# A change to a kernel

A Trainium2 kernel in Tile. Each change is traced through the code before it is run; then its result is given, and at the end why.

## The inputs

From the reference program:

~~~python
kernel_name = 'mk_macaron_d1_jaxref_r8_9a9d88'
~~~

The reference program's inputs, by name, type and shape:

~~~text
L0_attn_X: float32 [16, 256, 256]
L0_attn_Wq: float32 [256, 512]
L0_attn_Wk: float32 [256, 256]
L0_attn_Wv: float32 [256, 256]
L0_attn_Wo: float32 [512, 256]
L0_ffn_w_norm: float32 [256]
L0_ffn_w_router: float32 [256, 32]
L0_ffn_w_gate: float32 [32, 256, 176]
L0_ffn_w_up: float32 [32, 256, 176]
L0_ffn_w_down: float32 [32, 176, 256]
L0_ffn_sw_gate: float32 [256, 704]
L0_ffn_sw_up: float32 [256, 704]
L0_ffn_sw_down: float32 [704, 256]
L0_ffn_w_shared_gate: float32 [256, 1]
~~~

## The kernel

This version passes the check below.

~~~python
from contextlib import ExitStack
import numpy as np
import concourse.bass as bass
import concourse.tile as tile
from concourse import mybir
from concourse._compat import with_exitstack
F32 = mybir.dt.float32
BF16 = mybir.dt.bfloat16
I32 = mybir.dt.int32
AF = mybir.ActivationFunctionType
ALU = mybir.AluOpType
AX = mybir.AxisListType
PSUM = bass.MemoryType.PSUM
DRAM = bass.MemoryType.DRAM
P = 128
NB, T, C = 16, 256, 256
NTOK = NB * T
NT = NTOK // P
GT = 4
NG = NT // GT
GW = GT * P
NH, NKV, HD = 16, 8, 32
E, TOPK, F = 32, 4, 176
FR = 64
FE = F - FR
FS = 704
FC = [(0, 128), (128, 128), (256, 128), (384, 128), (512, 128), (640, FR)]
CAP = 128
LN_EPS = 1e-5
RMS_EPS = 1e-6
SOFTCAP = 50.0
QK_SCALE = 256.0 ** -0.5
TINY = float(np.finfo(np.float32).tiny)
XW = C + E
ET = mybir.EngineType
ROUTE_FILL, SLOT_FILL, FIRST_FILL, EXPERT_FILL, SUM_FILL, PROJECT_FILL = 3.0, 1.7, 6.0, (2.05, 2.3), 17.0, 1.5
LAST_FILL = 8.0
MASK_FILL, ROW_FILL = 4.0, 3.2
WARM = (9, 3)
AHEAD = 3
SPARE, FIRST_SPARE, LAST_SPARE = 4.0, 2.6, 6.0
_COLS = {}
_n = 0
for _name, _w in [("ident", P), ("cos", T), ("sin", T), ("triu", P), ("iota", CAP),
                  ("ustrict", P), ("last", P), ("block", P // NT), ("slot", 1), ("spare", 1), ("base", 1)]:
    _COLS[_name] = (_n, _w)
    _n += _w
NCONST = _n
def _constants():
    k = np.zeros((P, NCONST), np.float32)
    def put(name, value):
        o, w = _COLS[name]
        k[: value.shape[0], o : o + w] = value
    put("ident", np.eye(P))
    inv = (1.0 / np.float32(10000.0) ** (np.arange(0, HD, 2).astype(np.float32) / np.float32(HD))).astype(np.float32)
    freqs = np.arange(T, dtype=np.float32)[:, None] * inv[None, :]
    emb = np.concatenate([freqs, freqs], -1)
    put("cos", np.tile(np.cos(emb).T, (P // HD, 1)))
    sign = np.where(np.arange(HD) < HD // 2, -1.0, 1.0)
    put("sin", np.tile(np.sin(emb).T * sign[:, None], (P // HD, 1)))
    put("triu", np.triu(np.ones((P, P))))
    put("iota", np.tile(np.arange(CAP) + 0.5, (P, 1)))
    p = np.arange(P)[:, None]
    blocks = np.kron(np.eye(P // NT), np.ones((NT, NT)))
    put("ustrict", blocks * np.triu(np.ones((P, P)), 1))
    put("last", np.tile(p % NT == NT - 1, (1, P)))
    put("block", p // NT == np.arange(P // NT))
    put("slot", p + 0.5)
    put("spare", p + NTOK - P)
    put("base", p % NT * P)
    return k
@with_exitstack
def macaron_kernel(ctx: ExitStack, tc: tile.TileContext, X, Wq, Wk, Wv, Wo, w_norm, w_router, w_gate, w_up,
                   w_down, sw_gate, sw_up, sw_down, w_shared_gate, consts, out):
    nc = tc.nc
    xf = X.rearrange("b t c -> (b t) c")
    of = out.rearrange("b t c -> (b t) c")
    ctx.enter_context(tc.manual_schedule(engines={ET.PE}))
    cpool = ctx.enter_context(tc.tile_pool(name="consts", bufs=1))
    dram = ctx.enter_context(tc.tile_pool(name="dram", bufs=1, space=DRAM))
    stat = ctx.enter_context(tc.tile_pool(name="stat", bufs=3))
    rows = ctx.enter_context(tc.tile_pool(name="rows", bufs=2))
    big = ctx.enter_context(tc.tile_pool(name="big", bufs=2, space=PSUM))
    ps1 = ctx.enter_context(tc.tile_pool(name="ps1", bufs=2, space=PSUM))
    kc = cpool.tile([P, NCONST], F32, name="kc")
    x = cpool.tile([P, NT, C], F32, name="x")
    def load_x(g, parts=1):
        for i in range(g * GT, (g + 1) * GT, GT // parts):
            j = i + GT // parts
            nc.sync.dma_start(x[:, i:j, :], xf[i * P : j * P, :].rearrange("(t p) c -> p t c", p=P))
    load_x(0, 2)
    nc.sync.dma_start(kc[:, 0:P], consts[:, 0:P])
    def const(name, parts=P):
        o, w = _COLS[name]
        return kc[:parts, o : o + w]
    ident = const("ident")
    cosb = const("cos").unsqueeze(1).to_broadcast([P, 2, T])
    sinb = const("sin").unsqueeze(1).to_broadcast([P, 2, T])
    slot = const("slot")
    zero = cpool.tile([P, XW], F32, name="zero")
    nc.gpsimd.memset(zero, 0.0)
    power = cpool.tile([P, GT], F32, name="power")
    nc.gpsimd.memset(power, -0.5)
    wnorm = cpool.tile([P, 2], F32, name="wnorm")
    nc.sync.dma_start(wnorm, w_norm.rearrange("(c p) -> p c", p=P))
    wr = cpool.tile([P, 2, E + 1], F32, name="wr")
    nc.sync.dma_start(wr[:, :, 0:E], w_router.rearrange("(c p) e -> p c e", p=P))
    nc.sync.dma_start(wr[:, :, E : E + 1], w_shared_gate.rearrange("(c p) e -> p c e", p=P))
    sw = cpool.tile([P, 2, 2 * FS], F32, name="sw")
    swv = [w.rearrange("(c p) f -> p c f", p=P) for w in (sw_gate, sw_up)]
    f0 = FC[-1][0]
    for s in range(2):
        nc.sync.dma_start(sw[:, :, s * f0 : (s + 1) * f0], swv[s][:, :, 0:f0])
        nc.sync.dma_start(sw[:, :, 2 * f0 + s * FR : 2 * f0 + (s + 1) * FR], swv[s][:, :, f0:FS])
    load_x(1)
    swd = cpool.tile([P, len(FC), C], F32, name="swd")
    nc.sync.dma_start(swd[:, 0:5, :], sw_down[0:640, :].rearrange("(c p) d -> p c d", p=P))
    nc.gpsimd.memset(swd[FR:P, 5, :], 0.0)
    nc.sync.dma_start(swd[0:FR, 5, :], sw_down[640:FS, :])
    for g in range(2, NG):
        load_x(g)
    nc.sync.dma_start(kc[:, P:], consts[:, P:])
    triu = cpool.tile([P, P], BF16, name="triu")
    nc.vector.tensor_copy(triu, const("triu"))
    wq = cpool.tile([P, 2, 2, 2, P], F32, name="wq")
    wk = cpool.tile([P, 2, C], F32, name="wk")
    wv = cpool.tile([P, 2, C], F32, name="wv")
    wo = cpool.tile([P, 2, 2, C], F32, name="wo")
    def load_attention():
        for c in range(2):
            for m in range(2):
                for s in range(2):
                    tc.keep_in_program_order(nc.sync.dma_start(
                        wq[:, c, m, s].rearrange("p (i d) -> p i d", d=HD),
                        Wq[c * P : (c + 1) * P, m * 256 : (m + 1) * 256]
                        .rearrange("p (i s d) -> p s i d", s=2, d=HD)[:, s],
                    ))
        for w, given in ((wk, Wk), (wv, Wv)):
            tc.keep_in_program_order(nc.sync.dma_start(w, given.rearrange("(c p) d -> p c d", p=P)))
        for m in range(2):
            for i in range(4):
                tc.keep_in_program_order(nc.sync.dma_start(
                    wo[HD * i : HD * (i + 1), m],
                    Wo.rearrange("(m i s d) c -> m i d s c", m=2, i=4, s=2)[m, i],
                ))
    ones = cpool.tile([P, HD], F32, name="ones")
    nc.gpsimd.memset(ones, 1.0)
    def warm(count):
        pw = ps1.tile([P, C], F32, tag="aux", name="pw")
        for _ in range(count):
            nc.tensor.matmul(pw, lhsT=zero[:, 0:P], rhs=zero[:, 0:C], start=True, stop=True)
    warm(WARM[0])
    xnT = cpool.tile([P, 2, NTOK], F32, name="xnT")
    mask = cpool.tile([P, E, NT], BF16, name="mask")
    gate = cpool.tile([P, NT], F32, name="gate")
    xtab, acc = [], []
    for n in range(2):
        xt_ = dram.tile([NTOK + CAP, XW], F32, name=f"xtab{n}")
        nc.sync.dma_start(xt_[NTOK:, :], zero)
        xtab.append(xt_)
        acc.append(dram.tile([NTOK + CAP, C], F32, name=f"acc{n}"))
    def clear(n):
        r = (NTOK + CAP) // P
        tc.keep_in_program_order(
            nc.sync.dma_start(
                acc[n].rearrange("(p r) d -> p r d", r=r), zero[:, 0:C].unsqueeze(1).to_broadcast([P, r, C])
            )
        )
    def moments(g):
        mv = stat.tile([P, GT, 2], F32, name="mv", bufs=5)
        for t in range(GT):
            st = stat.tile([P, 6], F32, name="st")
            nc.vector.bn_stats(st, x[:, g * GT + t, :])
            nc.vector.bn_aggr(mv[:, t, :], st)
        return mv
    def root(name, mv, scale, add):
        s = stat.tile([P, GT], F32, name=name, bufs=5)
        nc.gpsimd.tensor_scalar(s, mv[:, :, 1], scale, add, ALU.mult, ALU.add)
        nc.gpsimd.tensor_tensor(s, s, power, ALU.pow)
        return s
    def route(n, g, rows):
        mv = moments(g)
        s2 = root("s2", mv, 1.0 + RMS_EPS, RMS_EPS * LN_EPS)
        s1 = root("s1", mv, 1.0, LN_EPS)
        xa = stat.tile([P, GT], F32, name="xa", bufs=5)
        nc.gpsimd.tensor_scalar(xa, s1, 0.5, 1.0, ALU.mult, ALU.add)
        xb = stat.tile([P, GT], F32, name="xb", bufs=5)
        nc.gpsimd.tensor_mul(xb, s1, mv[:, :, 0])
        nc.gpsimd.tensor_scalar_mul(xb, xb, -0.5)
        yield 0.0
        xr = rows.tile([P, GT, XW], F32, name="xr", bufs=2 if n else 3)
        for t in range(GT):
            i = g * GT + t
            nc.vector.tensor_scalar(
                xr[:, t, 0:C], x[:, i, :], mv[:, t, 0:1], s2[:, t : t + 1], ALU.subtract, ALU.mult
            )
        yield 0.0
        def mixed():
            for t in range(GT):
                i = g * GT + t
                nc.scalar.activation(
                    x[:, i, :], x[:, i, :], AF.Identity, bias=xb[:, t : t + 1], scale=xa[:, t : t + 1]
                )
        for h in range(GT // 2):
            pt = ps1.tile([P, 2, 2, P], F32, tag="mm", name="pt")
            for j in range(2):
                t = 2 * h + j
                for c in range(2):
                    nc.tensor.transpose(pt[:, c, j, :], xr[:, t, c * P : (c + 1) * P], ident)
            i0 = (g * GT + 2 * h) * P
            for c in range(2):
                nc.scalar.activation(
                    xnT[:, c, i0 : i0 + 2 * P], pt[:, c].rearrange("p j t -> p (j t)"), AF.Identity,
                    scale=wnorm[:, c : c + 1],
                )
            yield 0.5
            if h == 0:
                if n or g:
                    mixed()
                yield 0.0
        pl = ps1.tile([P, GT, E + 1], F32, tag="mm", name="pl")
        for t in range(GT):
            i = g * GT + t
            for c in range(2):
                nc.tensor.matmul(
                    pl[:, t, :], lhsT=xnT[:, c, i * P : (i + 1) * P], rhs=wr[:, c, :], start=(c == 0), stop=(c == 1)
                )
        lg = stat.tile([P, GT, E + 1], F32, name="lg", bufs=2)
        nc.vector.tensor_copy(lg, pl)
        nc.vector.tensor_copy(gate[:, g * GT : (g + 1) * GT], lg[:, :, E])
        mx = stat.tile([P, GT, 1], F32, name="mx")
        nc.vector.tensor_reduce(mx[:, :, 0], lg[:, :, 0:E], AX.X, ALU.max)
        ex = stat.tile([P, GT, E], F32, name="ex", bufs=2)
        nc.vector.tensor_sub(ex, lg[:, :, 0:E], mx.to_broadcast([P, GT, E]))
        yield 1.9
        nc.scalar.activation(ex, ex, AF.Exp)
        if n == 0 and g == 0:
            mixed()
        yield 0.0
        tot = stat.tile([P, GT, 1], F32, name="tot")
        nc.vector.tensor_reduce(tot[:, :, 0], ex, AX.X, ALU.add)
        nc.vector.reciprocal(tot, tot)
        pr = stat.tile([P, GT, E + 4], F32, name="pr", bufs=1)
        nc.vector.memset(pr[:, :, E : E + 4], -1.0)
        nc.vector.tensor_mul(ex, ex, tot.to_broadcast([P, GT, E]))
        nc.vector.scalar_tensor_tensor(pr[:, :, 0:E], ex, TINY, ex, ALU.is_ge, ALU.mult)
        nc.gpsimd.tensor_copy(xr[:, :, C:XW], pr[:, :, 0:E])
        nc.sync.dma_start(xtab[n][g * GW : (g + 1) * GW, :].rearrange("(t p) c -> p t c", p=P), xr)
        top = stat.tile([P, GT, 8], F32, name="top")
        hit = stat.tile([P, GT, E + 4], F32, name="hit", bufs=1)
        for t in range(GT):
            nc.vector.max(top[:, t, :], pr[:, t, 0:E])
        nc.vector.memset(top[:, :, TOPK:8], -1.0)
        for t in range(GT):
            nc.vector.match_replace(hit[:, t, :], top[:, t, :], pr[:, t, :], 2.0)
        nc.vector.tensor_single_scalar(
            mask[:, :, g * GT : (g + 1) * GT], hit[:, :, 0:E].rearrange("p t e -> p e t"), 1.5, ALU.is_gt
        )
        yield 0.0
    def slots(pool, idx, q):
        EG, NI = 8, P // NT
        NB_ = EG // NI
        iota = const("iota").unsqueeze(1).to_broadcast([P, NB_, CAP])
        block = [slice(NT * i, NT * (i + 1)) for i in range(NI)]
        pc = ps1.tile([P, NB_, P], F32, tag="mm", name="pc")
        for h in range(NB_):
            for i in range(NI):
                nc.tensor.matmul(
                    pc[block[i], h, :], lhsT=mask[:, q * EG + NI * h + i, :], rhs=triu, start=True, stop=True
                )
        cum = pool.tile([P, NB_, P + 1], F32, name="cum")
        nc.scalar.copy(cum[:, :, 0:P], pc)
        nc.vector.tensor_copy(cum[:, :, P : P + 1], const("base").unsqueeze(1).to_broadcast([P, NB_, 1]))
        cnt = pool.tile([P, NB_], F32, name="cnt")
        nc.vector.tensor_copy(cnt, cum[:, :, P - 1])
        yield 0.3
        px = ps1.tile([P, NB_], F32, tag="aux", name="px")
        nc.tensor.matmul(px, lhsT=const("ustrict"), rhs=cnt, start=True, stop=True)
        lo = pool.tile([P, NB_, 1], F32, name="lo")
        nc.vector.tensor_copy(lo[:, :, 0], px)
        hi = pool.tile([P, NB_, 1], F32, name="hi")
        nc.vector.tensor_add(hi[:, :, 0], lo[:, :, 0], cnt)
        hib = pool.tile([P, NB_, NI], F32, name="hib")
        nc.vector.tensor_mul(
            hib, hi.to_broadcast([P, NB_, NI]), const("block").unsqueeze(1).to_broadcast([P, NB_, NI])
        )
        yield 0.2
        pn = ps1.tile([P, EG], F32, tag="aux", name="pn")
        nc.tensor.matmul(pn, lhsT=const("last"), rhs=hib.rearrange("p h i -> p (h i)"), start=True, stop=True)
        empty = pool.tile([P, EG], F32, name="empty")
        nc.vector.tensor_scalar(empty, pn, slot, const("spare"), ALU.is_le, ALU.mult)
        sel = pool.tile([P, NB_, CAP], F32, name="sel")
        nc.vector.tensor_tensor(sel, iota, lo.to_broadcast([P, NB_, CAP]), ALU.is_ge)
        past = pool.tile([P, NB_, CAP], F32, name="past")
        nc.vector.tensor_tensor(past, iota, hi.to_broadcast([P, NB_, CAP]), ALU.is_ge)
        nc.gpsimd.tensor_sub(sel, sel, past)
        nc.vector.tensor_add(cum[:, :, 0:P], cum[:, :, 0:P], lo.to_broadcast([P, NB_, P]))
        yield 0.2
        row = pool.tile([P, NB_, NI], F32, name="row")
        for i0 in range(0, NI, 2):
            pa = [ps1.tile([P, NB_, P + 1], F32, tag="aux", name="pa") for _ in range(2)]
            for h in range(NB_):
                for j in range(2):
                    r = block[i0 + j]
                    nc.tensor.matmul(pa[j][:, h, :], lhsT=sel[r, h, :], rhs=cum[r, h, :], start=True, stop=True)
            for j in range(2):
                at = row[:, :, i0 + j]
                le = pool.tile([P, NB_, P], F32, name="le")
                nc.vector.tensor_single_scalar(le, pa[j][:, :, 0:P], slot, ALU.is_le)
                nc.vector.tensor_reduce(at, le, AX.X, ALU.add)
                nc.vector.tensor_add(at, at, pa[j][:, :, P])
            if i0 + 2 == NI:
                nc.vector.tensor_add(idx[:, q * EG : (q + 1) * EG], row.rearrange("p h i -> p (h i)"), empty)
            yield 0.5
    def shared(pool, g, last):
        sg = stat.tile([P, GT], F32, name="sg")
        nc.scalar.activation(sg, gate[:, g * GT : (g + 1) * GT], AF.Tanh, scale=0.5)
        nc.vector.tensor_scalar(sg, sg, 1.0, 0.125, ALU.add, ALU.mult)
        act = pool.tile([P, len(FC), GW], F32, name="act")
        cols = slice(g * GW, (g + 1) * GW)
        for k, (f0, fw) in enumerate(FC):
            pg = big.tile([P, 2, GW], F32, tag="big", name="pg")
            if fw == P:
                at = [f0, FC[-1][0] + f0]
                b = pg[:, 1, :]
            else:
                at = [2 * f0]
                b = pg[fw : 2 * fw, 0, :]
            for s, w0 in enumerate(at):
                for c in range(2):
                    nc.tensor.matmul(
                        pg[:, s, :], lhsT=sw[:, c, w0 : w0 + P], rhs=xnT[:, c, cols], start=(c == 0), stop=(c == 1)
                    )
            si = act[:fw, k, :]
            nc.scalar.activation(act[:, k, :], pg[:, 0, :], AF.Tanh, scale=0.5)
            nc.vector.scalar_tensor_tensor(si, si, 1.0, pg[:fw, 0, :], ALU.add, ALU.mult)
            nc.vector.tensor_mul(si, si, b)
            yield 1.7 * len(at)
        for t in range(GT):
            i = g * GT + t
            po = ps1.tile([P, C], F32, tag="mm", name="po")
            for k in range(len(FC)):
                nc.tensor.matmul(
                    po, lhsT=act[:, k, t * P : (t + 1) * P], rhs=swd[:, k, :], start=(k == 0),
                    stop=(k == len(FC) - 1),
                )
            nc.vector.scalar_tensor_tensor(x[:, i, :], po, sg[:, t : t + 1], x[:, i, :], ALU.mult, ALU.add)
            last(i)
            yield 2.6
    def expert(pool, n, e, idx, wd):
        xg = pool.tile([P, XW], F32, name="xg", bufs=AHEAD + 3)
        nc.gpsimd.indirect_dma_start(
            out=xg, out_offset=None, in_=xtab[n],
            in_offset=bass.IndirectOffsetOnAxis(ap=idx[:, e : e + 1], axis=0),
            bounds_check=NTOK + CAP - 1, oob_is_err=True,
        )
        yield
        wgu = pool.tile([P, 2, 2 * F], F32, name="wgu", bufs=3)
        for s, w in enumerate((w_gate, w_up)):
            w = w[e].rearrange("(c p) f -> p c f", p=P)
            nc.sync.dma_start(wgu[:, :, s * FE : (s + 1) * FE], w[:, :, 0:FE])
            nc.sync.dma_start(wgu[:, :, 2 * FE + s * FR : 2 * FE + (s + 1) * FR], w[:, :, FE:F])
        nc.sync.dma_start(wd[:, 0], w_down[e, 0:FE, :])
        nc.sync.dma_start(wd[0:FR, 1], w_down[e, FE:F, :])
        pt = ps1.tile([P, 2, P], F32, tag="mm", name="pte")
        for c in range(2):
            nc.tensor.transpose(pt[:, c, :], xg[:, c * P : (c + 1) * P], ident)
        xgT = pool.tile([P, 2, P], F32, name="xgT", bufs=2)
        for c in range(2):
            nc.scalar.activation(xgT[:, c, :], pt[:, c, :], AF.Identity, scale=wnorm[:, c : c + 1])
        yield
        pg = ps1.tile([P, 3, P], F32, tag="aux", name="pge")
        for n_, w0, fw in ((0, 0, FE), (2, 2 * FE, 2 * FR), (1, FE, FE)):
            for c in range(2):
                nc.tensor.matmul(
                    pg[:fw, n_, :], lhsT=wgu[:, c, w0 : w0 + fw], rhs=xgT[:, c, :], start=(c == 0), stop=(c == 1)
                )
        si = pool.tile([FE, 2, P], F32, name="sie", bufs=2)
        a = pg[:FE].rearrange("p n t -> p t n")[:, :, 0:3:2].rearrange("p t n -> p n t")
        nc.scalar.activation(si, a, AF.Tanh, scale=0.5)
        nc.vector.scalar_tensor_tensor(si, si, 1.0, a, ALU.add, ALU.mult)
        nc.vector.tensor_mul(si[:, 0, :], si[:, 0, :], pg[:FE, 1])
        nc.vector.tensor_mul(si[:FR, 1, :], si[:FR, 1, :], pg[FR : 2 * FR, 2])
        yield
        po = ps1.tile([P, C], F32, tag="aux", name="poe")
        for k in range(2):
            nc.tensor.matmul(po, lhsT=si[:, k, :], rhs=wd[:, k, :], start=(k == 0), stop=(k == 1))
        y = pool.tile([P, C], F32, name="y", bufs=4)
        nc.vector.tensor_scalar(y, po, xg[:, C + e : C + e + 1], 0.25, ALU.mult, ALU.mult)
        nc.gpsimd.indirect_dma_start(
            out=acc[n], out_offset=bass.IndirectOffsetOnAxis(ap=idx[:, e : e + 1], axis=0),
            in_=y, in_offset=None, bounds_check=NTOK + CAP - 1, oob_is_err=True, compute_op=ALU.add,
        )
        yield
    def read_sums(pool, n, g, bufs):
        a = pool.tile([P, GT, C], F32, name="a", bufs=bufs)
        nc.sync.dma_start(a, acc[n][g * GW : (g + 1) * GW, :].rearrange("(t p) c -> p t c", p=P))
        return a
    def add_sums(g, a):
        nc.gpsimd.tensor_add(x[:, g * GT : (g + 1) * GT, :], x[:, g * GT : (g + 1) * GT, :], a)
    made = [[] for _ in range(NG)]
    def project(pool, g):
        a = read_sums(pool, 0, g, 1)
        yield 0.0
        add_sums(g, a)
        yield 0.0
        mv = moments(g)
        s1 = root("s1", mv, 1.0, LN_EPS)
        hb = stat.tile([P, GT], F32, name="hb")
        nc.gpsimd.tensor_mul(hb, s1, mv[:, :, 0])
        nc.gpsimd.tensor_scalar_mul(hb, hb, -1.0)
        yield 0.0
        for t in range(GT):
            nc.scalar.activation(
                a[:, t, :], x[:, g * GT + t, :], AF.Identity, bias=hb[:, t : t + 1], scale=s1[:, t : t + 1]
            )
        yield 0.0
        hT = pool.tile([P, 2, GW], F32, name="hT")
        for p in range(GT // 2):
            pt = ps1.tile([P, 2, 2, P], F32, tag="mm", name="pta")
            for j in range(2):
                t = 2 * p + j
                for c in range(2):
                    nc.tensor.transpose(pt[:, c, j, :], a[:, t, c * P : (c + 1) * P], ident)
            nc.scalar.copy(
                hT[:, :, 2 * p * P : 2 * (p + 1) * P].rearrange("p c (j t) -> p c j t", t=P), pt
            )
            yield 0.5
        def turned(dst, weights):
            pq = ps1.tile([P, GW], F32, tag="mm", name="pq")
            for c in range(2):
                nc.tensor.matmul(pq, lhsT=weights[:, c, :], rhs=hT[:, c, :], start=(c == 0), stop=(c == 1))
            qs = pool.tile([P, 2, T], F32, name="qs", bufs=2)
            nc.vector.stream_shuffle(
                qs.rearrange("p b t -> p (b t)"), pq, [(d + HD // 2) % HD for d in range(HD)]
            )
            dst = dst.rearrange("p (b t) -> p b t", t=T)
            nc.vector.tensor_mul(dst, pq.rearrange("p (b t) -> p b t", t=T), cosb)
            nc.gpsimd.tensor_mul(qs, qs, sinb)
            nc.gpsimd.tensor_add(dst, dst, qs)
        qT = pool.tile([P, 2, 2, GW], F32, name="qT", bufs=2)
        kT = pool.tile([P, 2, GW], F32, name="kT", bufs=2)
        made[g] += [qT, kT]
        for m in range(2):
            turned(kT[:, m, :], wk[:, :, m * P : (m + 1) * P])
            yield 1.75
            for s in range(2):
                turned(qT[:, m, s, :], wq[:, :, m, s, :])
                yield 1.75
            if m == 0:
                v = pool.tile([P, GT, NKV, HD], F32, name="v", bufs=2)
                made[g].append(v)
                for p in range(GT // 2):
                    pv = ps1.tile([P, 2, C], F32, tag="mm", name="pv")
                    for j in range(2):
                        t = 2 * p + j
                        for c in range(2):
                            nc.tensor.matmul(
                                pv[:, j, :], lhsT=hT[:, c, t * P : (t + 1) * P], rhs=wv[:, c, :], start=(c == 0),
                                stop=(c == 1),
                            )
                    nc.vector.tensor_copy(
                        v[:, 2 * p : 2 * (p + 1)].rearrange("p j h d -> p j (h d)"), pv
                    )
                    yield 1.75
    def exponentials(dst, sc):
        parts = [dst[:, 2 * h : 2 * h + 2] for h in range(2)]
        flat = [p.rearrange("p i m s t -> p i (m s t)") for p in parts]
        for h in range(2):
            nc.scalar.activation(flat[h], sc[h], AF.Tanh, scale=QK_SCALE / SOFTCAP)
        for h in range(2):
            nc.scalar.activation(flat[h], flat[h], AF.Exp, scale=SOFTCAP)
            diag = parts[h][..., 0:P].rearrange("p i m s t -> p (i m s) t")
            nc.gpsimd.affine_select(
                out=diag, in_=diag, compare_op=ALU.is_ge, fill=0.0,
                base=0, pattern=[[0, diag.shape[1]], [1, P]], channel_multiplier=-1,
            )
    def scores(pool, b, chunks, qT, kT, k0):
        t0, w = b * T, T - k0
        dst = pool.tile([P, 4, len(chunks), 2, w], F32, name=f"p{w}", bufs=3 - len(chunks))
        sc = [big.tile([P, 2, 2 * T], F32, tag="big", name="sc") for _ in range(2)]
        for n_, m in enumerate(chunks):
            for i in range(4):
                r = slice(HD * i, HD * (i + 1))
                nc.tensor.matmul(
                    sc[i // 2][:, i % 2, n_ * 2 * w : (n_ + 1) * 2 * w].rearrange("p (s t) -> p s t", s=2),
                    lhsT=kT[r, m, t0 + k0 : t0 + k0 + P], rhs=qT[r, m, :, t0 + k0 : t0 + T],
                    start=True, stop=True,
                )
        exponentials(dst, sc)
        return [dst[:, :, n_] for n_ in range(len(chunks))]
    def late_sums(pool, pa, pb):
        dst = pool.tile([P, 4, 2, P], F32, name="plate", bufs=1)
        nc.vector.tensor_add(dst, pa[:, :, :, P:T], pb)
        return dst
    def values(pool, u, v, pa, pb, pc, yT):
        _, b, m = u
        y = ps1.tile([P, 2, T], F32, tag="aux", name="y")
        den = ps1.tile([P, 2, T], F32, tag="aux", name="den")
        late = slice(P, T)
        va, vb = [[v[:, 2 * b + j, 4 * m + i, :] for i in range(4)] for j in range(2)]
        products = [
            (y, slice(0, T), va, pa, True, False),
            (y, late, vb, pb, False, True),
        ]
        if pc is None:
            products = [(den, slice(0, T), [ones] * 4, pa, True, False)] + products
            products += [(den, late, [ones] * 4, pb, False, True)]
        else:
            products = [(den, slice(0, P), [ones] * 4, pa[:, :, :, 0:P], True, True)] + products
            products += [(den, late, [ones] * 4, pc, True, True)]
        for dst, at, w, p, start, stop in products:
            for i in range(4):
                nc.tensor.matmul(dst[HD * i : HD * (i + 1), :, at], lhsT=w[i], rhs=p[:, i], start=start, stop=stop)
        dT = pool.tile([P, 2 * T // HD, HD], F32, name="dT")
        nc.vector.transpose(dT.rearrange("p n d -> p (n d)"), den.rearrange("p s t -> p (s t)"))
        rc = stat.tile([P, 2 * T // HD, 1], F32, name="rc")
        nc.vector.reciprocal(rc, dT[:, :, 0:1])
        rb = pool.tile([P, 2 * T // HD, HD], F32, name="rb")
        nc.vector.transpose(rb, rc.to_broadcast([P, 2 * T // HD, HD]))
        nc.vector.tensor_mul(
            yT[:, m].rearrange("p s t -> p (s t)"), y.rearrange("p s t -> p (s t)"),
            rb.rearrange("p n d -> p (n d)"),
        )
    def project_out(g, b, yT):
        for qh in range(2):
            t = g * GT + 2 * b + qh
            po = ps1.tile([P, C], F32, tag="mm", name="poa")
            for c in range(4):
                nc.tensor.matmul(
                    po, lhsT=yT[:, c // 2, c % 2, qh * P : (qh + 1) * P], rhs=wo[:, c // 2, c % 2, :],
                    start=(c == 0), stop=(c == 3),
                )
            nc.vector.tensor_add(x[:, t, :], po, x[:, t, :])
    def advance(work, count=1):
        for _ in range(count if work else 0):
            next(work, None)
    class Fill:
        def __init__(self, pool, last=lambda i: None):
            self.ready = 0
            self.done = 0
            self.left = 0.0
            self.steps = 0
            self.works = [shared(pool, g, last) for g in range(NG)]
        def step(self):
            if self.done >= min(self.ready, NG):
                return None
            cost = next(self.works[self.done], None)
            if cost is None:
                self.done += 1
                self.steps = 0
                return self.step()
            self.steps += 1
            return cost
        def gates(self):
            while self.steps % (len(FC) + GT) < len(FC) and self.step() is not None:
                pass
        def take(self, us):
            self.left += us
            while self.left > 0:
                cost = self.step()
                if cost is None:
                    self.left = 0.0
                    return
                self.left -= cost
        def finish(self, groups):
            while self.done < groups and self.step() is not None:
                pass
    def feed_forward(n, pool, works, fill, routed=None):
        for g, work in works.items():
            later = [works.get(g + d) for d in range(3)]
            next(work)
            if g == 0:
                next(later[1])
            fill.take(ROUTE_FILL)
            advance(work, 2)
            advance(later[1])
            if n == 0 and g == 0:
                warm(WARM[1])
            fill.take(ROUTE_FILL)
            advance(work, 2)
            advance(later[2])
            fill.ready = g + 1
            fill.take(ROUTE_FILL)
            next(work)
        if n == 0:
            routed.close()
            clear(0)
            load_attention()
        idx = pool.tile([P, E], I32, name="idx")
        fill.take(MASK_FILL)
        with tc.tile_pool(name=f"slots{n}", bufs=4, side="right", reuse_waits="tile") as sp:
            works = [slots(sp, idx, q) for q in range(E // 8)]
            for step in range(5):
                for w in works:
                    next(w)
                    fill.take(SLOT_FILL if step < 3 else ROW_FILL)
        fill.take(FIRST_FILL)
        wds = [pool.tile([FE, 2, C], F32, name=f"wd{i}") for i in range(3)]
        for wd in wds:
            nc.gpsimd.memset(wd[FR:FE, 1, :], 0.0)
        steps = [expert(pool, n, e, idx, wds[e % 3]) for e in range(E)]
        for e in range(AHEAD):
            next(steps[e])
        with tc.manual_schedule(engines={ET.Pool}):
            for e in range(E + 2):
                if e + AHEAD < E:
                    next(steps[e + AHEAD])
                for late in range(3):
                    if 0 <= e - late < E:
                        next(steps[e - late], None)
                fill.take(EXPERT_FILL[n])
    sh = ctx.enter_context(tc.tile_pool(name="shared", bufs=1))
    fill = Fill(sh)
    proj = ExitStack()
    with tc.tile_pool(name="ffn0", bufs=1) as pool:
        rows0 = ExitStack()
        xrows = rows0.enter_context(tc.tile_pool(name="rows0", bufs=3, side="right"))
        first = {g: route(0, g, xrows) for g in range(NG)}
        advance(first[0], 2)
        feed_forward(0, pool, first, fill, rows0)
        clear(1)
        ordered = ExitStack()
        ordered.enter_context(tc.manual_schedule(engines={ET.DVE, ET.Activation, ET.Pool}))
        pp = proj.enter_context(tc.tile_pool(name="proj", bufs=1, side="right", reuse_waits="tile"))
        projects = {0: project(pp, 0)}
        next(projects[0])
        fill.take(SUM_FILL)
        advance(projects[0], 2)
        fill.take(FIRST_FILL)
        next(projects[0])
        fill.take(PROJECT_FILL)
        advance(projects[0], 2)
        fill.finish(2)
        projects[1] = project(pp, 1)
        for k in range(8):
            advance(projects[1], k in (0, 2, 4, 6))
            advance(projects[0])
            fill.take(PROJECT_FILL if k < 6 else 0.0)
        advance(projects[1], 2)
        projects[2] = project(pp, 2)
        next(projects[2])
    def store(i, tiles=1):
        nc.sync.dma_start(
            of[i * P : (i + tiles) * P, :].rearrange("(t p) c -> p t c", p=P), x[:, i : i + tiles, :]
        )
    sums, late = {}, []
    def end(i, engine=nc.vector):
        if i // GT in sums:
            engine.tensor_add(x[:, i, :], x[:, i, :], sums[i // GT][:, i % GT, :])
            store(i)
        else:
            late.append(i)
    fill2 = Fill(sh, end)
    with tc.tile_pool(name="attn", bufs=1, reuse_waits="tile") as pool:
        early, later, routing = {}, {}, {}
        def spare_time(us):
            (fill if fill.done < NG else fill2).take(us)
        for n in range(2 * NG + 1):
            g, b = divmod(n, 2)
            past = divmod(n - 1, 2)
            mine, ahead = projects.get(g + 1), projects.get(g + 2)
            def between():
                if mine is None:
                    fill2.step()
                else:
                    advance(mine)
            def unit_values(m):
                if n:
                    values(pool, (*past, m), made[past[0]][2], early.pop((*past, m)), later[past][m], sums_of[m], yT)
            def unit_sums(m):
                return late_sums(pool, early[(*past, m)], later[past][m]) if 1 < n < 2 * NG - 1 else None
            sums_of = {}
            if n:
                yT = pool.tile([P, 2, 2, T], F32, name="yT")
                sums_of[0] = unit_sums(0)
            unit_values(0)
            if n:
                sums_of[1] = unit_sums(1)
            if b == 0:
                advance(ahead)
            if g < NG:
                early[g, b, 0] = scores(pool, b, [0], *made[g][:2], 0)[0]
            between()
            if b == 1:
                advance(ahead)
            advance(routing.get(g - 2))
            unit_values(1)
            if g < NG:
                early[g, b, 1] = scores(pool, b, [1], *made[g][:2], 0)[0]
            if n < 2 * NG - 1:
                between()
            if b == 1:
                advance(routing.get(g - 1))
            if n == 0:
                advance(mine, 2)
            elif g < NG:
                project_out(*past, yT)
            if b == 0 and g < NG:
                advance(routing.get(g - 2))
            elif b == 1:
                advance(routing.get(g - 1))
                advance(routing.get(g - 2))
            if g < NG:
                later[g, b] = scores(pool, b, [0, 1], *made[g][:2], P)
            else:
                fill2.step()
                project_out(*past, yT)
                advance(routing.get(g - 2))
            if b == 0:
                if g >= 1:
                    routing[g - 1] = route(1, g - 1, rows)
                    next(routing[g - 1])
                    fill2.ready = max(g - 1, 0)
                advance(mine, 1 if n == 0 else 2)
                if g < 2:
                    spare_time(FIRST_SPARE)
                elif g == NG - 1:
                    fill2.step()
                advance(ahead)
                advance(routing.get(g - 2))
            else:
                advance(mine)
                if g < NG - 2:
                    spare_time(FIRST_SPARE if g == 0 else SPARE)
                elif g == NG - 2:
                    fill2.gates()
                else:
                    fill2.take(LAST_SPARE)
                advance(mine)
                advance(ahead, 2)
                if g + 3 < NG:
                    projects[g + 3] = project(pp, g + 3)
                    next(projects[g + 3])
            fill.finish(min(g + 3, NG))
        advance(routing[NG - 2], 2)
        advance(routing[NG - 1])
        fill2.ready = NG - 1
        fill2.take(LAST_FILL)
        ordered.close()
    proj.close()
    with tc.tile_pool(name="ffn1", bufs=1, reuse_waits="tile") as pool:
        feed_forward(1, pool, {NG - 1: routing[NG - 1]}, fill2)
        begun = fill2.done
        with tc.tile_pool(name="sums", bufs=1, side="right", reuse_waits="tile") as sp:
            for g in [begun, *range(begun), *range(begun + 1, NG)]:
                sums[g] = read_sums(sp, 1, g, NG)
            for g in range(begun):
                add_sums(g, sums[g])
                store(g * GT, GT)
            for i in late:
                if i // GT >= begun:
                    end(i, nc.gpsimd)
            fill2.finish(NG)
_INS = ["L0_attn_X", "L0_attn_Wq", "L0_attn_Wk", "L0_attn_Wv", "L0_attn_Wo", "L0_ffn_w_norm", "L0_ffn_w_router",
        "L0_ffn_w_gate", "L0_ffn_w_up", "L0_ffn_w_down", "L0_ffn_sw_gate", "L0_ffn_sw_up", "L0_ffn_sw_down",
        "L0_ffn_w_shared_gate"]
def kernel(**inputs):
    import concourse.bacc as bacc
    from concourse.bass_utils import run_bass_kernel_spmd
    nc = bacc.Bacc("TRN2", target_bir_lowering=False, num_devices=1)
    arrays, args = {}, []
    given = {name: np.ascontiguousarray(inputs[name]) for name in _INS}
    given["constants"] = _constants()
    for name, a in given.items():
        arrays[f"in_{name}"] = a
        args.append(nc.dram_tensor(f"in_{name}", a.shape, mybir.dt.from_np(a.dtype), kind="ExternalInput").ap())
    args.append(nc.dram_tensor("out_0", (NB, T, C), F32, kind="ExternalOutput").ap())
    with tile.TileContext(nc) as tc:
        macaron_kernel(tc, *args)
    return run_bass_kernel_spmd(nc, [arrays], core_ids=[0]).results[0]["out_0"]
~~~

## The check

Each version is built for the chip and then run in the instruction-level simulator with its race detector on. The run must end, and the outputs must be finite and agree with the reference within bounds. A version can fail by a data race, a semaphore race, a deadlock, NaN or inf, wrong values, a read of memory that it has not written, or a refusal by the build. The simulator fills memory that was never written with NaN and refuses most reads of bytes that still belong to an earlier tile. Tile gives a tile its slot at its first write; tiles of one tag take their slots in the order in which the code first writes them, while other ready work may be reordered; a deadlock over slots is found when the kernel is built. The race detector takes semaphore waits and drains, with what follows from them, as order. Queue order serves between TensorE's matmuls and transposes, except in the row-tile case below; on another engine it does not order a compute instruction's write after an earlier compute instruction's read, whatever the distance. It also counts as data races, when nothing orders them, two engines on one PSUM bank and 32-partition quadrant, reads included; two matmuls from different row tiles of one tiling mode into one bank and quadrant; and two Pool instructions in which different Q7 cores both read or both write the same 16 partitions, the cores being counted from each operand's start partition. A wait on an engine's compute instruction covers its earlier compute instructions. Most reads of SBUF or PSUM bytes last written under another tensor's name are refused, padding included.

## Change 1, to the kernel above

~~~diff
--- before.py
+++ after.py
@@ -312,41 +312,64 @@
             if i0 + 2 == NI:
                 nc.vector.tensor_add(idx[:, q * EG : (q + 1) * EG], row.rearrange("p h i -> p (h i)"), empty)
             yield 0.5
-    def shared(pool, g, last):
+    def shared(pool, g, last, paired, wide):
         sg = stat.tile([P, GT], F32, name="sg")
         nc.scalar.activation(sg, gate[:, g * GT : (g + 1) * GT], AF.Tanh, scale=0.5)
         nc.vector.tensor_scalar(sg, sg, 1.0, 0.125, ALU.add, ALU.mult)
         act = pool.tile([P, len(FC), GW], F32, name="act")
         cols = slice(g * GW, (g + 1) * GW)
-        for k, (f0, fw) in enumerate(FC):
+        rest = len(FC) - 1
+        for k in range(rest + 1) if paired is None else [rest, *range(rest)]:
+            f0, fw = FC[k]
             pg = big.tile([P, 2, GW], F32, tag="big", name="pg")
-            if fw == P:
-                at = [f0, FC[-1][0] + f0]
-                b = pg[:, 1, :]
-            else:
-                at = [2 * f0]
-                b = pg[fw : 2 * fw, 0, :]
+            at = [f0, FC[-1][0] + f0] if fw == P else [2 * f0]
             for s, w0 in enumerate(at):
                 for c in range(2):
                     nc.tensor.matmul(
                         pg[:, s, :], lhsT=sw[:, c, w0 : w0 + P], rhs=xnT[:, c, cols], start=(c == 0), stop=(c == 1)
                     )
-            si = act[:fw, k, :]
-            nc.scalar.activation(act[:, k, :], pg[:, 0, :], AF.Tanh, scale=0.5)
-            nc.vector.scalar_tensor_tensor(si, si, 1.0, pg[:fw, 0, :], ALU.add, ALU.mult)
-            nc.vector.tensor_mul(si, si, b)
+            if fw == P:
+                parts = [(act[:, k, :], pg[:, 0, :], pg[:, 1, :])]
+            elif paired is not None:
+                halves = [(slice(h * fw, (h + 1) * fw), slice(h * GW // 2, (h + 1) * GW // 2)) for h in range(2)]
+                parts = [(act[r, k, t], pg[0:fw, 0, t], pg[fw : 2 * fw, 0, t]) for r, t in halves]
+            else:
+                nc.scalar.activation(act[:, k, :], pg[:, 0, :], AF.Tanh, scale=0.5)
+                parts = [(act[0:fw, k, :], pg[0:fw, 0, :], pg[fw : 2 * fw, 0, :])]
+            for si, a, b in parts:
+                if fw == P or paired is not None:
+                    nc.scalar.activation(si, a, AF.Tanh, scale=0.5)
+                nc.vector.scalar_tensor_tensor(si, si, 1.0, a, ALU.add, ALU.mult)
+                nc.vector.tensor_mul(si, si, b)
             yield 1.7 * len(at)
-        for t in range(GT):
+        if paired is not None:
+            pos = big.tile([P, 2, GW], F32, tag="big", name="pos")
+            pos = [pos[:, h, 0:C] for h in range(2)]
+            if wide():
+                pos += [ps1.tile([P, C], F32, tag="aux", name="pos") for _ in range(2)]
+            else:
+                more = big.tile([P, 2, GW], F32, tag="big", name="pos")
+                pos += [more[:, h, 0:C] for h in range(2)]
+            pos = [pos[t % 2 * 2 + t // 2] for t in range(GT)]
+            for t in (0, 2, 1, 3):
+                r = slice(t // 2 * FR, (t // 2 + 1) * FR)
+                nc.tensor.matmul(
+                    pos[t], lhsT=act[r, rest, t * P : (t + 1) * P], rhs=paired[r, :], start=True, stop=False
+                )
+        for n, t in enumerate(range(GT) if paired is None else (0, 2, 1, 3)):
             i = g * GT + t
-            po = ps1.tile([P, C], F32, tag="mm", name="po")
-            for k in range(len(FC)):
+            if paired is not None:
+                po = pos[t]
+            else:
+                po = ps1.tile([P, C], F32, tag="mm", name="po")
+            for k in range(rest + 1 if paired is None else rest):
                 nc.tensor.matmul(
-                    po, lhsT=act[:, k, t * P : (t + 1) * P], rhs=swd[:, k, :], start=(k == 0),
-                    stop=(k == len(FC) - 1),
+                    po, lhsT=act[:, k, t * P : (t + 1) * P], rhs=swd[:, k, :], start=(k == 0 and paired is None),
+                    stop=(k == rest if paired is None else k == rest - 1),
                 )
             nc.vector.scalar_tensor_tensor(x[:, i, :], po, sg[:, t : t + 1], x[:, i, :], ALU.mult, ALU.add)
             last(i)
-            yield 2.6
+            yield (2.6 if paired is None else 2.1 if n else 3.4)
     def expert(pool, n, e, idx, wd):
         xg = pool.tile([P, XW], F32, name="xg", bufs=AHEAD + 3)
         nc.gpsimd.indirect_dma_start(
@@ -541,10 +564,14 @@
             self.done = 0
             self.left = 0.0
             self.steps = 0
-            self.works = [shared(pool, g, last) for g in range(NG)]
+            self.paired = None
+            self.wide = False
+            self.works = [None] * NG
+            self.begin = lambda g: shared(pool, g, last, self.paired, lambda: self.wide)
         def step(self):
             if self.done >= min(self.ready, NG):
                 return None
+            self.works[self.done] = self.works[self.done] or self.begin(self.done)
             cost = next(self.works[self.done], None)
             if cost is None:
                 self.done += 1
@@ -600,6 +627,11 @@
         for wd in wds:
             nc.gpsimd.memset(wd[FR:FE, 1, :], 0.0)
         steps = [expert(pool, n, e, idx, wds[e % 3]) for e in range(E)]
+        twice = pool.tile([P, C], F32, name="twice")
+        for h in range(2):
+            nc.sync.dma_start(twice[h * FR : (h + 1) * FR, :], sw_down[640:FS, :])
+        if n == 1:
+            fill.paired = twice
         for e in range(AHEAD):
             next(steps[e])
         with tc.manual_schedule(engines={ET.Pool}):
@@ -619,6 +651,8 @@
         first = {g: route(0, g, xrows) for g in range(NG)}
         advance(first[0], 2)
         feed_forward(0, pool, first, fill, rows0)
+        if n == 0:
+            fill.paired = None
         clear(1)
         ordered = ExitStack()
         ordered.enter_context(tc.manual_schedule(engines={ET.DVE, ET.Activation, ET.Pool}))
@@ -751,6 +785,7 @@
             for i in late:
                 if i // GT >= begun:
                     end(i, nc.gpsimd)
+            fill2.wide = True
             fill2.finish(NG)
 _INS = ["L0_attn_X", "L0_attn_Wq", "L0_attn_Wk", "L0_attn_Wv", "L0_attn_Wo", "L0_ffn_w_norm", "L0_ffn_w_router",
         "L0_ffn_w_gate", "L0_ffn_w_up", "L0_ffn_w_down", "L0_ffn_sw_gate", "L0_ffn_sw_up", "L0_ffn_sw_down",
~~~

### Trace

1. The diff, hunk by hunk.
   - `shared`: new arguments `paired` and `wide`. The chunk order becomes 5,0,1,2,3,4 when paired. The 64-wide chunk is split into two token halves on partitions 0-63 and 64-127 of `act[:, 5]`. The output sums `pos` come from tag `big` (plus `aux` when wide), with K=64 matmuls first.
   - `Fill`: `works` is created lazily through `begin`, with `paired` and `wide` fields.
   - `feed_forward`: a new SBUF tile `twice` [128, 256] F32, two loads from `sw_down[640:FS, :]`, and `fill.paired = twice` when n is 1.
   - Main body: `if n == 0: fill.paired = None`, and `fill2.wide = True` before the last `finish`.

2. Is `n` bound at `if n == 0:` in the main body? `for n in range(2):` over `xtab` runs earlier in the same function and leaves n = 1. There is no NameError; the branch is skipped. `feed_forward(0, ...)` never sets `paired`, since that needs its own n == 1, so `fill.paired` is None anyway. The line is dead but harmless.

3. Lazy start. `self.works[self.done] = self.works[self.done] or self.begin(self.done)`: a generator is truthy, so a started one is kept. `shared` captures `paired` at its start. A `fill2` group begun in attention or in `FIRST_FILL` keeps None and its old path throughout; a group begun after `fill.paired = twice` is paired throughout. `gates` counts 6 + 4 yields, still 10 on both paths.

4. The unpaired path. For k = 0..4, `parts` is one triple and does tanh, `scalar_tensor_tensor`, `tensor_mul` as before. For k = 5 the full-width tanh is issued, then rows 0:64 are multiplied; rows 64:128 hold finite tanh values against zeroed `swd[FR:P, 5, :]`. `start=(k == 0 and paired is None)` and `stop=(k == rest ...)` give the old flags.

5. The paired 64-wide chunk. `w0` = 1280, so `sw[:, c, 1280:1408]` is 64 gate columns then 64 up columns: gate in `pg[0:64, 0]`, up in `pg[64:128, 0]`. Half 0: `act[0:64, 5, 0:256]`, a = `pg[0:64, 0, 0:256]`, b = `pg[64:128, 0, 0:256]`. Half 1: `act[64:128, 5, 256:512]` with columns 256:512. ACT reads start partition 0 and writes 64. DVE takes one SBUF input and one PSUM input in each operation, which keeps to the limit of one PSUM tensor input per VectorE instruction in the Trainium skill's PSUM page. It also never has two SBUF inputs in different quadrants. Starts of 0 and 64 are quadrant starts. Operands are legal.

6. Can ACT's tanh of half 1 meet DVE's read of half 0? Both read bank `pg[:, 0]`, quadrants 0 and 1, and neither depends on the other's data. That would be the counted PSUM conflict, reads included. However, `pg` is one tensor and Tile serialises any pair from two engines on one bank within a tensor. The same tracking separates DVE's half-0 reads of `b` on quadrants 2-3 from ACT. The order comes from semaphores, so this costs time only.

7. What do the K=64 matmuls read?
   - t=0: r = 0:64, columns 0:128, written by half 0.
   - t=2: r = 64:128, columns 256:384, written by half 1.
   - t=1: r = 0:64, columns 128:256.
   - t=3: r = 64:128, columns 384:512.

   `act[0:64, 5, 256:512]` and `act[64:128, 5, 0:256]` stay unwritten and unread, because the full-K loop is `range(rest)`, k = 0..4. `paired[r, :]` is rows 640..703 of `sw_down` in both halves, each loaded by its own DMA. The product is the same term as before. `lhsT` and `rhs` share their start partition.

8. PSUM banks and accumulation. A `big` tile is 2 × 512 × 4 = 4096 bytes, two banks. `pos[t % 2 * 2 + t // 2]` maps t=0 to index 0, t=1 to 2, t=2 to 1, t=3 to 3. Thus t=0 and t=2 take the two banks of the first tile; t=1 and t=3 take the two banks of `more`, or one `aux` bank each. Do the concurrent row tiles at 0 and 64 share a bank? No: four outputs, four banks. Each bank gets one `start=True`, with M=128, clearing all four quadrants, which the PSUM page gives as the zero region; then five `start=False` matmuls, the last with stop. No other `start=True` lands in that bank in between.

9. Does the K=64 matmul race with the K=128 ones on its bank? Row tile 64 of 64-row mode and the full array are different tiling modes; the counted race is between different row tiles of one mode. Queue order therefore serves. Between groups, a bank passes from row tile 64 to row tile 0 only after DVE's `scalar_tensor_tensor` read, on which the slot's release waits.

10. Slots and deadlock.
   - Not wide: `pos` and `more` take both `big` slots. Their earlier owners are the `pg` tiles of k = 3 and 4, whose readers are ACT and DVE operations already traced and not dependent on `pos`. The expert code uses only `mm` and `aux`, so a yield between tokens holding `big` blocks nobody. Next group's k=5 `pg` waits for t=0 and t=2; the following one for t=1 and t=3. All are earlier in PE order.
   - Wide: flagged just before `fill2.finish(NG)`, after every expert step, so `aux` holds only finished `poe` tiles. First writes are t=1 then t=3, in allocation order. A group past its `wide()` call keeps its choice.
   - `act` has one buffer: the next group's first write waits for this group's last matmul on PE, which covers the earlier ones.

11. Token order 0,2,1,3: `last(i)` is `end`. During experts `sums` is empty, so tiles go to `late`, and the loops over `begun` and `late` select by group. After that each tile adds its own `sums[i // GT][:, i % GT, :]` and stores its own rows. Order does not matter; `sg[:, t : t + 1]` follows t.

12. `twice` lifetime and space. For n=1 it lives in `ffn1`, which encloses `fill2.finish(NG)`. For n=0 it is loaded and unread. Growth is 1024 bytes. The tightest point is `ffn0` with `proj`. Constants are 103,936; `stat` 5,120; `rows` 9,216; `act` 12,288; `ffn0` 29,824 + 1,024; `proj` 45,056. The total is 206,464 against about 212,992, so 6.5 KB remains. With `ffn1`, `sums` adds 32,768 instead of 45,056, which is smaller.

13. Weighing. No new read lacks a writer, no bank is shared by row tiles of one mode, and flags and shapes agree. The riskiest access is half 1's tanh on the bank DVE is reading for half 0; it is closed by both slices belonging to the single tile `pg = big.tile([P, 2, GW], F32, tag="big", name="pg")`, over which Tile orders engines by bank. Second is the mix of K=64 and K=128 into one bank, closed by the two being different tiling modes. The forecast is a pass.

Verdict before the run: it passes the check (chance of passing: 85 in 100).

### Result

The version passed the check. It also gave the right result on a Trainium2 chip.

## Why change 1 passed

A near version deadlocked:

~~~text
DeadlockException: Deadlock detected!
Tile a_3355 (needed by I-3356, InstDMACopy from kernel.py::420) is waiting for a slot of tag 'a' (without tag= or offset=, a tile's tag is its name) of pool 'proj' (bufs=1); all of that tag's slots are held by a_3088.
Tile sc_3156 (needed by I-3159, InstMatmult from kernel.py::508) is waiting for a slot of tag 'big' of pool 'big' (bufs=2); all of that tag's slots are held by pos_3005, sc_3155.
If the tiles on a line above must be live at the same time, raise bufs= for their tag or give some of them another tag.
  line 803, in kernel: with tile.TileContext(nc) as tc:
~~~

From that version to this one:

~~~diff
--- before.py
+++ after.py
@@ -631,5 +631,6 @@
         for h in range(2):
             nc.sync.dma_start(twice[h * FR : (h + 1) * FR, :], sw_down[640:FS, :])
-        fill.paired = twice
+        if n == 1:
+            fill.paired = twice
         for e in range(AHEAD):
             next(steps[e])
~~~

The weak place is tag `big`, with two slots. A paired group in its non-wide form puts its four output sums in two `big` tiles and keeps them across the yields between tokens, while `scores` needs two `big` tiles for `sc`. PE is under `manual_schedule`, so its instructions keep program order.

The near version set `fill.paired = twice` in both calls of `feed_forward`. The reset `if n == 0:` in the main body could not undo it: there `n` is 1, left by `for n in range(2):`. So `fill` paired its groups before attention. The message shows `sc_3156` waiting for a `big` slot held by `pos_3005` and `sc_3155`. `pos_3005` is likely the second tile, `more`, of a half-finished group whose last token matmuls stand after the scores in PE order; `sc_3155` cannot be released before the scores it belongs to go on. The wait of `a_3355` on `a_3088` looks like a consequence.

`if n == 1:` keeps `fill.paired` at None for all of `fill`. `fill2` gets it only inside the second `feed_forward`, after the last `scores`, where experts use only `mm` and `aux`. The rule comes from the message and the slot order that the check states.

The trace in hindsight. The forecast was right. Steps 2, 3 and 10 decided it: pairing never starts before the second `feed_forward`, and the experts do not use `big`. Step 10 left out the other user of that tag, `scores`, and step 13 ranked bank sharing as the chief risk, not the held slots.

Step 12 is false in "The tightest point is `ffn0` with `proj`". Its 206,464 bytes recount, but attention needs more: `attn` takes 36,864, so 130,560 + 36,864 + 45,056 = 212,480, leaving a few hundred bytes of about 212,800. `twice` is not live there, so the verdict stands. The result settles the doubts on `pg` reads, row tiles and space.

To carry over. When a change makes a generator keep PSUM tiles across its yields, list every user of that tag that can run before it resumes, and check that the flag enabling it is off there, including which value a reused loop name holds.
